# A change to a kernel

A Trainium2 kernel in raw Bass. Each change is traced through the code before it is run; then its result is given, and at the end why.

## The inputs

From the reference program:

~~~python
kernel_name = 'mk_adaln_ffn_d2_seqx_r4_bd91c2'
~~~

The reference program's inputs, by name, type and shape:

~~~text
x: float32 [128, 64, 1024]
cond_128: float32 [128, 128]
fside_S_0: float32 [64]
L0_cond_W0: float32 [128, 128]
L0_cond_b0: float32 [128]
L0_cond_W1: float32 [128, 128]
L0_cond_b1: float32 [128]
L0_cond_W2: float32 [128, 8]
L0_cond_b2: float32 [8]
L0_cond_weight: float32 [8, 64, 64, 1]
L0_cond_bias_k: float32 [8, 64]
L0_ffn_W_base: float32 [1024, 1024]
L0_ffn_b_base: float32 [1024]
L0_ffn_W_gate: float32 [8, 1024]
L0_ffn_W_thr: float32 [1, 1024]
L0_ffn_b_thr: float32 [1]
L0_ffn_A: float32 [8, 16, 1024]
L0_ffn_B: float32 [8, 1024, 16]
L1_cond_weight: float32 [64, 16, 9]
L1_cond_c_weight: float32 [64, 128]
L1_ffn_gate_w: float32 [8, 1024]
L1_ffn_base_w: float32 [1024, 1024]
L1_ffn_base_b: float32 [1024]
L1_ffn_lora_A: float32 [8, 16, 1024]
L1_ffn_lora_B: float32 [8, 1024, 16]
~~~

## The kernel

This version passes the check below. Parts that the changes do not touch are left out, as marked.

~~~python
import concourse.bass as bass
from concourse import mybir
from contextlib import ExitStack
F32 = mybir.dt.float32
F32R = mybir.dt.float32r
U32 = mybir.dt.uint32
ALU = mybir.AluOpType
ACT = mybir.ActivationFunctionType
AX = mybir.AxisListType
P = 128
C = 64
H = 1024
KT = H // P
HB = 512
E_, R_ = 8, 16
ER = E_ * R_
NAG = (ER + E_ + 2, ER + E_)
G, GC = 4, 16
TAPS, REACH = 9, 4
BR = 8
Q = H // BR
EIGHTHS = ((0, 3), (3, 6), (6, 8))
BANK0 = tuple(a * H // BR for a, _ in EIGHTHS)
UP_EIGHTHS = (0, 1, 2, 6, 3, 4, 5, 7)
BANKN = tuple((b - a) * H // BR for a, b in EIGHTHS)
NW = H + NAG[0]
BG = P // GC
SHIFT_ROWS = ((0, 112), (112, P - 1))
SHIFTS = 16 * len(SHIFT_ROWS)
STORE0 = 16 * (1 + BG)
# ... lines 31 to 39 stand in the diff
NC = 4
CH = H // NC
def bcast(ap, axis, n):
    v = ap.unsqueeze(axis)
    shape = list(v.shape)
    shape[axis] = n
    return v.broadcast_to(shape)
def build(nc, x, condw, condr, mixw, l0w, l0b, l0B, convw, l1w, l1b, l1B, out):
    NT = x.shape[0]
    STEPS = NT // P
    STORED0 = STORE0 * (STEPS // 2)
    x1 = nc.dram_tensor("x1_scratch", [NT, H], F32).ap()
# ... lines 52 to 54 left out
    with ExitStack() as ctx:
        def sb(name, shape, dt=F32):
            return ctx.enter_context(nc.sbuf_tensor(name, shape, dt))
        def sem(name):
            return ctx.enter_context(nc.semaphore(name))
        stage = sb("stage", [P, KT, NW])
        Whi, Wlo = sb("Whi", [P, KT, NW], F32R), sb("Wlo", [P, KT, NW], F32R)
        Bhi, Blo = sb("Bhi", [P, 2, H], F32R), sb("Blo", [P, 2, H], F32R)
        CT = sb("CT", [P, G, 2, 2, P], F32R)
        shifted = sb("shifted", [P, 2, HB])
        bias = sb("bias", [P, H])
        Xraw = sb("Xraw", [P, 2, H])
        Xhi, Xlo = sb("Xhi", [P, H], F32R), sb("Xlo", [P, H], F32R)
        Y = sb("Y", [P, H])
        Yhi, Ylo = sb("Yhi", [P, 2, H], F32R), sb("Ylo", [P, 2, H], F32R)
        res = sb("res", [P, 2, H])
        outb = sb("outb", [P, 2, H])
        row = sb("row", [P, 2, P])
        attb = sb("attb", [P, STEPS, MODES])
        mixbuf = sb("mixbuf", [P, 2, MODES * C])
        mixT, prod = (mixbuf[:, i, :].rearrange("p (k o) -> p k o", k=MODES) for i in range(2))
        side = mixbuf[:, :, :]
        agg = sb("agg", [P, C])
        M = sb("M", [P, 2, P], F32R)
# ... lines 79 to 90 left out
        diff, idxf, e2, s2, r2 = small[:, 1:2], small[:, 56:58], small[:, 58:59], small[:, 59:60], small[:, 60:61]
        hot2, hot12 = small[:, 24:32], small[:, 32:40]
        psB = ctx.enter_context(nc.psum_tensor("psB", [P, 6, HB], F32))
        psT = ctx.enter_context(nc.psum_tensor("psT", [P, 2, HB], F32))
        psG, psW = psB[:, 0, :], psB[:, 1, :]
# ... lines 96 to 101 stand in the diff
        conds = outb[:, 1, 0:condw.shape[1]]
        w0s, emb, w1s = (conds[:, k * P:(k + 1) * P] for k in range(3))
        w2s, cws = conds[:, 3 * P:3 * P + MODES], conds[:, 3 * P + MODES:3 * P + MODES + C]
        b0s, b1s = conds[:, 456:457], conds[:, 457:458]
        condrs = Y[:, 2 * P:2 * P + condr.shape[0] - MODES * C]
# ... lines 107 to 113 left out
        arow, crow = outb[0:STEPS, 1, 768:896], outb[0:STEPS, 1, 896:1024]
        flat = stage[:, KT - 2:KT, :].rearrange("p k n -> p (k n)")
        b1raw = flat[:, 0:H]
        craw = flat[:, H:H + G * 2 * P].rearrange("p (g w n) -> p g w n", g=G, w=2)
        b0raw = outb[:, 0, :]
        cond_in, condr_in, mix_in = sem("cond_in"), sem("condr_in"), sem("mix_in")
        b0_in, bias_in = sem("b0_in"), sem("bias_in")
        w_in = [sem(f"w_in{k}") for k in range(KT)]
        l1s_in, conv_zero, conv_in = sem("l1s_in"), sem("conv_zero"), sem("conv_in")
        ident_zero, consts = sem("ident_zero"), sem("consts")
        mm_cond, act_cond, dve_cond = sem("mm_cond"), sem("act_cond"), sem("dve_cond")
        diag_zero, diag_in = sem("diag_zero"), sem("diag_in")
        row_copied, att_copied = sem("row_copied"), sem("att_copied")
        cond_out, att_in = sem("cond_out"), sem("att_in")
        w_hi, w_lo, w_loP = sem("w_hi"), sem("w_lo"), sem("w_loP")
        s_hi, s_lo, s_loP = sem("s_hi"), sem("s_lo"), sem("s_loP")
        base_tile = sem("base_tile")
        x_loaded = [sem(f"x_loaded{p}") for p in range(2)]
        g_loaded = [sem(f"g_loaded{p}") for p in range(2)]
        r_loaded = [sem(f"r_loaded{p}") for p in range(2)]
        row_loaded = [sem(f"row_loaded{p}") for p in range(2)]
        stored = [sem(f"stored{p}") for p in range(2)]
        side_zero, side_out, side_in, y_sum = sem("side_zero"), sem("side_out"), [sem(f"side_in{h}") for h in range(2)], sem("y_sum")
        x_hi, x_lo = sem("x_hi"), sem("x_lo")
        prod_ready, agg_ready, m_hi, m_lo = sem("prod_ready"), sem("agg_ready"), sem("m_hi"), sem("m_lo")
        mixed, y_part, y_chunk, yhi_half, ylo_half = sem("mixed"), sem("y_part"), sem("y_chunk"), sem("yhi_half"), sem("ylo_half")
        base_done, ag_copied = sem("base_done"), sem("ag_copied")
        nmax_ready, exp_ready, gate0 = sem("nmax_ready"), sem("exp_ready"), sem("gate0")
        m8_ready, diff_ready, exp2_ready, gate1 = sem("m8_ready"), sem("diff_ready"), sem("exp2_ready"), sem("gate1")
        hw_ready, tr_done, ht_hi, ht_lo = sem("hw_ready"), sem("tr_done"), sem("ht_hi"), sem("ht_lo")
        wts_ready, up_done = sem("wts_ready"), sem("up_done")
        res_ready, rest_added, o_done = sem("res_ready"), sem("rest_added"), sem("o_done")
        def as_f32(ap):
            return ap.bitcast(F32)
        def run(eng, step):
# ... lines 149 to 152 left out
            for lay in range(2):
                first = lay * STEPS
                for n in range(PEELED[lay]):
                    peeled(first + n)
                with eng.Fori((first + PEELED[lay]) // 2, (first + STEPS) // 2 - 1) as j:
                    step(j, 0, lay, lay, lay, lay)
                    step(j, 1, lay, lay, lay, lay)
                peeled(first + STEPS - 2)
                peeled(first + STEPS - 1)
        def before(j, par):
            return (j, 0) if par else (j - 1, 1)
        def after(j, par):
            return (j + 1, 0) if par else (j, 1)
        block = ctx.enter_context(nc.Block())
        @block.sync
# ... lines 168 to 174 stand in the diff
                sp.dma_start(row[:, par, :], rows[layer, bass.ds(n - layer * STEPS, 1), :].rearrange("a t -> (a t)")
                             .partition_broadcast(P)).then_inc(row_loaded[par], 16)
            sp.dma_start(conds, condw).then_inc(cond_in, 16)
            sp.dma_start(Xraw[:, 0, 0:H], x[0:P, :]).then_inc(x_loaded[0], 16)
# ... lines 179 to 190 stand in the diff
            sp.dma_start(rows[0], arow).then_inc(cond_out, 16)
            sp.dma_start(rows[1], crow).then_inc(cond_out, 16)
            sp.wait_ge(cond_out, 48)
            for a in range(2):
                sp.dma_start(attb[a * C:(a + 1) * C, :, :].rearrange("p s k -> p (s k)"),
                             atts[a].rearrange("s k -> (s k)").partition_broadcast(C)).then_inc(att_in, 16)
            def conv_weights(rs):
                for r in rs:
                    to = craw[r * GC:(r + 1) * GC, :, :, :].rearrange("p g w (t o) -> p g w t o", o=GC)
                    t0, t1 = max(0, r - REACH), min(BR, r + REACH + 1)
                    u0 = t0 + REACH - r
                    sp.dma_start(to[:, :, 0, t0:t1, :], convw[:, :, u0:u0 + t1 - t0, :]).then_inc(conv_in, 16)
                    if r < REACH:
                        t0, t1, u0 = r + REACH, BR, 0
# ... lines 205 to 221 stand in the diff
                    for h in range(2):
# ... lines 223 to 244 stand in the diff
            def shift(j, par, h):
                m = 2 * j + par - STEPS
                sp.wait_ge(side_out, NC * m + NC)
                if isinstance(m, int) and m == 0:
                    sp.wait_ge(side_zero, 1)
                for p0, p1 in SHIFT_ROWS:
                    here, there = slice(p0, p1), slice(p0 + 1, p1 + 1)
                    src, dst = (there, here) if h else (here, there)
                    sp.dma_start(shifted[dst, h, :], side[src, h, :]).then_inc(side_in[h], 16)
            def store(j, par, layer):
                n = 2 * j + par
                sp.wait_ge(o_done, n + 1)
                to = x1 if layer == 0 else out
                sp.dma_start(to[bass.ds((n - layer * STEPS) * P, P), :], outb[:, par, :]).then_inc(stored[par], 16)
# ... lines 259 to 268 left out
        def _(pool):
# ... lines 270 to 272 left out
            pool.affine_select(out=ident[:, :], in_=ident[:, :], compare_op=ALU.not_equal, fill=1.0, base=0,
                               pattern=[[-1, P]], channel_multiplier=1).then_inc(consts, 1)
            for e in range(E_):
                last = pool.memset(iota[:, e:e + 1], float(e))
# ... lines 277 to 283 stand in the diff
                pieces = PIECES if layer == 0 else 1
                for i in range(pieces):
                    piece = slice(i * w // pieces, (i + 1) * w // pieces)
                    last = pool.tensor_tensor(Wlo[:, k, piece], stage[:, k, piece], as_f32(Whi[:, k, piece]),
                                              ALU.subtract)
                last.then_inc(w_loP, 1)
            def low_x(j, par, layer):
                n = 2 * j + par
                w = H // PIECES
# ... lines 293 to 304 stand in the diff
                    pool.wait_ge(x_loaded[par], 16 * (j + 1))
                    if not (isinstance(j, int) and j == 0):
                        pool.wait_ge(o_done, n - 1)
# ... lines 308 to 314 stand in the diff
                    if isinstance(j, int) and n == STEPS:
                        pool.wait_ge(bias_in, 32)
                    pool.wait_ge(r_loaded[par], 16 * (j - STEPS // 2 + 1))
                    for i in range(PIECES):
                        piece = slice(i * H // PIECES, (i + 1) * H // PIECES)
                        last = pool.tensor_tensor(res[:, par, piece], res[:, par, piece], bias[:, piece], ALU.add)
                    last.then_inc(res_ready, 1)
            pool.wait_ge(bias_in, 16)
            residual(0, 0, 0)
            pool.wait_ge(mm_cond, 10)
            pool.wait_ge(cond_out, 48)
            residual(0, 1, 0)
            def step(j, par, lay0, lay, lay1, lay2):
                n = 2 * j + par
# ... lines 329 to 335 stand in the diff
                        split_lo(k, 1)
                if lay1 is not None and not (isinstance(j, int) and n == 0):
                    residual(*after(j, par), lay1)
                if isinstance(j, int) and n == 1:
                    pool.wait_ge(w_hi, KT)
                    pool.wait_ge(w_lo, len(LOW_W[0]))
# ... lines 342 to 347 stand in the diff
                    pool.tensor_tensor(CT[:, :, 1, :, :], craw, as_f32(CT[:, :, 0, :, :]), ALU.subtract)\
                        .then_inc(s_loP, 1)
# ... lines 350 to 362 stand in the diff
                    act.wait_ge(x_loaded[par], 16 * (j + 1))
                else:
# ... lines 365 to 371 stand in the diff
                nc.scalar.copy(M[C:P, 0, C:P], agg[C:P, :]).then_inc(m_hi, 1)
            def split_y(j, par, layer, halves):
                n = 2 * j + par
                if 0 in halves and not (isinstance(j, int) and j == 0):
                    act.wait_ge(base_done, n - 1)
                for h in halves:
                    if layer == 0:
                        act.wait_ge(y_chunk, NC * n + 2 * h + 2)
                    else:
                        act.wait_ge(y_sum, 2 * (n - STEPS) + h + 1)
                    nc.scalar.copy(Yhi[:, par, h * HB:(h + 1) * HB], Y[:, h * HB:(h + 1) * HB])\
                        .then_inc(yhi_half, 1)
            def copy_side(j, par, chunks):
                m = 2 * j + par - STEPS
                for c in chunks:
                    act.wait_ge(y_chunk, NC * (m + STEPS) + c + 1)
# ... lines 388 to 392 left out
                    bank = psT[:, c % 2, :].rearrange("p (b s t o) -> p b s t o", b=2, s=2, t=BR)
                    to = side.rearrange("p h (t b o) -> p b (h t) o", t=REACH, b=BG)
                    nc.scalar.copy(to[:, 2 * c:2 * c + 2], bank[:, :, 1]).then_inc(side_out, 1)
            def split_w(k, layer):
                act.wait_ge(w_in[k], 16 * (layer + 1))
                if layer:
                    if k < KT - 1:
                        act.wait_ge(base_tile, k + 1)
                    else:
                        act.wait_ge(base_done, STEPS)
                w = H + NAG[layer]
                nc.scalar.copy(Whi[:, k, 0:w], stage[:, k, 0:w]).then_inc(w_hi, 1)
            act.wait_ge(mm_cond, 1)
            nc.scalar.activation(h0, psG[:, 0:P], ACT.Gelu, bias=b0s).then_inc(act_cond, 1)
            act.wait_ge(mm_cond, 3)
            nc.scalar.activation(h1, psW[:, 0:P], ACT.Gelu, bias=b1s).then_inc(act_cond, 1)
            act.wait_ge(dve_cond, 2)
            for a in range(2):
                nc.scalar.activation(ex[:, a, :], lg[:, a, :], ACT.Exp, bias=nmx2[:, a:a + 1],
                                     accum_out=sum2[:, a:a + 1]).then_inc(act_cond, 1)
            high_x(0, 0, 0)
            act.wait_ge(consts, 3)
# ... lines 415 to 427 stand in the diff
            def step(j, par, lay0, lay, lay1, lay2):
                n = 2 * j + par
                last_of_0 = isinstance(j, int) and n == STEPS - 1
                if lay0 is not None:
                    weigh(*before(j, par), lay0)
                if lay1 == 0:
                    split_y(*after(j, par), 0, range(0, 1))
                    if lay2 is not None:
                        high_x(j + 1, par, lay2)
                    if lay0 is not None:
                        high_ht(*before(j, par))
                    split_y(*after(j, par), 0, range(1, 2))
# ... lines 440 to 488 left out
        def _(dve):
            def mixing_matrix(n):
                nc.vector.tensor_tensor(prod, mixT, bcast(attv(n), 2, C), ALU.mult)\
                    .then_inc(prod_ready, 1)
                dve.wait_ge(prod_ready, n + 1)
                if not (isinstance(n, int) and n == 0):
                    dve.wait_ge(m_hi, n)
                nc.vector.tensor_reduce(agg[:, :], prod.rearrange("p k o -> p o k"), AX.X, ALU.add)\
                    .then_inc(agg_ready, 1)
            def low_m(n):
                dve.wait_ge(agg_ready, n + 1)
                dve.wait_ge(m_hi, n + 1)
                nc.vector.tensor_tensor(M[0:C, 1, 0:C], agg[0:C, :], as_f32(M[0:C, 0, 0:C]), ALU.subtract)
                nc.vector.tensor_tensor(M[C:P, 1, C:P], agg[C:P, :], as_f32(M[C:P, 0, C:P]), ALU.subtract)\
                    .then_inc(m_lo, 1)
            def attv(n):
                if isinstance(n, int):
                    return att1 if n == 1 else attb[:, n, :]
                return attb[:, bass.ds(n, 1), :].rearrange("p a k -> p (a k)")
            def evacuate_y(j, par, layer, chunks):
                n = 2 * j + par
                if 0 in chunks and isinstance(n, int) and n < 2:
                    dve.wait_ge(row_copied, n + 1)
                elif 0 in chunks:
                    dve.wait_ge(row_loaded[par], 16 * j)
                for c in chunks:
                    h = c // 2
# ... lines 516 to 526 stand in the diff
                        y = Y[:, :].rearrange("p (t b o) -> p b t o", t=BR, b=BG)[:, 2 * c:2 * c + 2]
                        add = bcast(row[:, par, c * 2 * GC:(c + 1) * 2 * GC].rearrange("p (b o) -> p b o", b=2), 2, BR)
                        nc.vector.tensor_tensor(y, bank[:, :, 0], add, ALU.add).then_inc(y_chunk, 1)
            def add_shifted(j, par, h):
                m = 2 * j + par - STEPS
                dve.wait_ge(side_in[h], SHIFTS * (m + 1))
                dve.wait_ge(y_chunk, NC * (m + STEPS) + NC)
                y = Y[:, h * HB:(h + 1) * HB]
                nc.vector.tensor_tensor(y, shifted[:, h, :], y, ALU.add).then_inc(y_sum, 1)
            def split_y(j, par, layer, halves):
                n = 2 * j + par
                for h in halves:
                    dve.wait_ge(yhi_half, 2 * n + h + 1)
                    nc.vector.tensor_tensor(Ylo[:, par, h * HB:(h + 1) * HB], Y[:, h * HB:(h + 1) * HB],
                                            as_f32(Yhi[:, par, h * HB:(h + 1) * HB]), ALU.subtract)\
                        .then_inc(ylo_half, 1)
            def split_w(k, layer):
                dve.wait_ge(w_hi, KT * layer + k + 1)
                w = H + NAG[layer]
                nc.vector.tensor_tensor(Wlo[:, k, 0:w], stage[:, k, 0:w], as_f32(Whi[:, k, 0:w]), ALU.subtract)\
                    .then_inc(w_lo, 1)
# ... lines 548 to 553 left out
            def emit(j, par, layer):
# ... lines 555 to 560 left out
                to = outb[:, par, :].rearrange("p (r q) -> p r q" if layer == 0 else "p (q r) -> p r q", r=BR)
                for b, (r0, r1) in enumerate(EIGHTHS):
# ... lines 563 to 568 left out
                    last = nc.vector.tensor_tensor(
# ... lines 570 to 578 left out
            nc.vector.tensor_tensor(crow.rearrange("p (a o) -> p a o", a=2),
                                    psT[0:STEPS, 0, 0:P].rearrange("p (a o) -> p a o", a=2),
                                    bcast(cbs, 1, 2), ALU.add).then_inc(dve_cond, 1)
# ... lines 582 to 585 left out
            nc.vector.tensor_tensor(att, ex, bcast(rec2, 2, MODES), ALU.mult).then_inc(dve_cond, 1)
            dve.wait_ge(mix_in, 32)
            dve.wait_ge(mm_cond, 5)
            nc.vector.tensor_tensor(prod, mixT, bcast(att_banks[0], 2, C), ALU.mult).then_inc(prod_ready, 1)
            dve.wait_ge(mm_cond, 6)
            nc.vector.tensor_copy(att_turned, att_turned_bank).then_inc(dve_cond, 1)
            dve.wait_ge(prod_ready, 1)
            nc.vector.tensor_reduce(agg[:, :], prod.rearrange("p k o -> p o k"), AX.X, ALU.add).then_inc(agg_ready, 1)
            dve.wait_ge(mm_cond, 8)
# ... lines 595 to 613 stand in the diff
                nc.vector.tensor_reduce(nmax, logits, AX.X, ALU.max, negate=True).then_inc(nmax_ready, 1)
                dve.wait_ge(exp_ready, n + 1)
                nc.vector.tensor_scalar(den[:, 1:2], texp, 1.0, 8.0, ALU.add, ALU.mult).then_inc(gate0, 1)
                dve.wait_ge(gate0, g + 1)
                nc.vector.reciprocal(rec, den).then_inc(gate0, 1)
                dve.wait_ge(gate0, g + 2)
                nc.vector.tensor_scalar(adapted, eg, rec[:, 0:1], rec[:, 1:2], ALU.mult, ALU.subtract)\
                    .then_inc(gate0, 1)
                dve.wait_ge(gate0, g + 3)
                nc.vector.tensor_scalar(wrelu, adapted, 0.0, 0.0, ALU.max, ALU.add, accum_out=wsum).then_inc(gate0, 1)
                dve.wait_ge(gate0, g + 4)
                nc.vector.scalar_tensor_tensor(guard, wsum, 0.0, wsum, ALU.is_equal, ALU.add).then_inc(gate0, 1)
# ... lines 626 to 648 left out
            def weigh(j, par, layer):
                n = 2 * j + par
                w = NAG[layer]
                bank = psB[:, 3 * par + 2, BANKN[2]:BANKN[2] + w]
                dve.wait_ge(base_done, n + 1)
                nc.vector.tensor_copy(ag[:, 0:w], bank).then_inc(ag_copied, 1)
                (gates0 if layer == 0 else gates1)(j, par, bank[:, ER:ER + E_]).then_inc(wts_ready, 1)
# ... lines 656 to 659 left out
                nc.vector.tensor_tensor(hw[:, :].rearrange("p (e r) -> p e r", e=E_),
                                        ag[:, 0:ER].rearrange("p (e r) -> p e r", e=E_),
                                        bcast(wts, 2, R_), ALU.mult).then_inc(hw_ready, 1)
            def low_ht(j, par):
                n = 2 * j + par
                dve.wait_ge(ht_hi, n + 1)
                nc.vector.tensor_tensor(HTlo[:, :], turned(par), as_f32(HThi[:, :]), ALU.subtract).then_inc(ht_lo, 1)
            def step(j, par, lay0, lay, lay1, lay2):
                n = 2 * j + par
                last_of_0 = isinstance(j, int) and n == STEPS - 1
                if lay0 is not None:
                    weigh(*before(j, par), lay0)
# ... lines 672 to 686 stand in the diff
                    split_y(*after(j, par), 0, range(0, 1))
                    evacuate_y(*after(j, par), 0, range(3, NC))
                    if lay0 is not None:
                        low_ht(*before(j, par))
                        add_rest(*before(j, par))
                    split_y(*after(j, par), 0, range(1, 2))
                    if lay2 == 0:
                        low_m(n + 2)
                    if lay0 is not None:
                        emit(*before(j, par), lay0)
                elif last_of_0:
# ... lines 698 to 731 left out
        def _(pe):
            mm = nc.tensor.matmul
            def mix(j, par, layer, c):
                n = 2 * j + par
                if c == 0:
                    pe.wait_ge(x_hi, n + 1)
                    pe.wait_ge(x_lo, n + 1)
                    if layer == 0:
                        pe.wait_ge(m_hi, n + 1)
                        pe.wait_ge(m_lo, n + 1)
                    elif isinstance(j, int) and n == STEPS:
                        pe.wait_ge(s_hi, 3)
                        pe.wait_ge(s_loP, 2)
                if layer == 1 and not (isinstance(j, int) and n == STEPS and c < 2):
                    pe.wait_ge(side_out, NC * (n - STEPS) + c - 1)
                elif not (isinstance(n, int) and n == 0 and c < 2):
                    pe.wait_ge(y_chunk, NC * n + c - 1)
                for t in range(2):
# ... lines 750 to 756 stand in the diff
                        hi, lo = (CT[:, k % G, s, :, :].rearrange("p w n -> p (w n)") for s in range(2))
                        mm(to, Xhi[:, xs], hi, start=True, stop=False)
                        mm(to, Xhi[:, xs], lo, start=False, stop=False)
                        last = mm(to, Xlo[:, xs], hi, start=False, stop=True)
                last.then_inc(mixed, 1)
            def base(j, par, layer, k, banks=range(3)):
                n = 2 * j + par
                if k % (KT // 2) == 0:
                    pe.wait_ge(yhi_half, 2 * n + 1 + 2 * k // KT)
# ... lines 766 to 772 stand in the diff
                yh, yl = Yhi[:, par, k * P:(k + 1) * P], Ylo[:, par, k * P:(k + 1) * P]
                for y, w in ((yh, Whi), (yh, Wlo), (yl, Whi)):
                    for b in banks:
                        cols = BANKN[b] + (NAG[layer] if b == 2 else 0)
                        last = mm(psB[:, 3 * par + b, 0:cols], y, w[:, k, BANK0[b]:BANK0[b] + cols],
                                  start=(k == 0 and y is yh and w is Whi), stop=(k == KT - 1 and y is yl))
                if isinstance(j, int) and n == STEPS - 1 and k < KT - 1:
                    last.then_inc(base_tile, 1)
                if k == KT - 1 and 2 in banks:
                    last.then_inc(base_done, 1)
            def turn(j, par):
# ... lines 784 to 787 left out
                mm(turned(par), hw[:, :], ident[:, :], start=True, stop=True, is_transpose=True).then_inc(tr_done, 1)
            def up(j, par, layer, banks=range(2)):
# ... lines 790 to 795 left out
                for y, w in ((HThi, Bhi), (HThi, Blo), (HTlo, Bhi)):
                    for b in banks:
                        last = mm(psB[:, 3 * par + b, :], y[:, :], w[:, layer, b * HB:(b + 1) * HB],
                                  start=False, stop=(y is HTlo), skip_group_check=True)
                last.then_inc(up_done, 1)
            pe.wait_ge(cond_in, 16)
            mm(psG[:, 0:P], w0s, emb, start=True, stop=True).then_inc(mm_cond, 1)
            for a in range(2):
                last = mm(psT[0:STEPS, 0, a * C:(a + 1) * C], emb[:, a * STEPS:(a + 1) * STEPS], cws,
                          start=True, stop=True)
            last.then_inc(mm_cond, 1)
            pe.wait_ge(act_cond, 1)
            mm(psW[:, 0:P], w1s, h0, start=True, stop=True).then_inc(mm_cond, 1)
            pe.wait_ge(act_cond, 2)
            for a in range(2):
                last = mm(psG[0:STEPS, 128 + a * E_:128 + (a + 1) * E_], h1[:, a * STEPS:(a + 1) * STEPS], w2s,
                          start=True, stop=True)
            last.then_inc(mm_cond, 1)
            pe.wait_ge(consts, 3)
# ... lines 815 to 821 stand in the diff
            def spread_att(n):
                for a in range(2):
                    last = mm(att_banks[n][a * C:(a + 1) * C, :], one_tile(n, C), att[:, a, :], start=True, stop=True)
                last.then_inc(mm_cond, 1)
            spread_att(0)
            mm(att_turned_bank, att_flat, ident[0:STEPS, 0:STEPS], start=True, stop=True).then_inc(mm_cond, 1)
            spread_att(1)
            pe.wait_ge(diag_in, 32)
# ... lines 830 to 845 stand in the diff
                    turn(*before(j, par))
                    for k in range(2):
                        base(j, par, lay, k, (0,))
                    up(*before(j, par), lay0)
                    for k in range(2, KT):
                        base(j, par, lay, k, (0,))
                    turn(j, par)
                    for k in range(2):
                        base(j, par, lay, k, (1,))
                    up(j, par, lay, (0,))
                    for k in range(2, KT):
# ... lines 857 to 863 stand in the diff
                        turn(*before(j, par))
                    for c in range(NC):
                        if k == mix_after[c] and lay1 is not None:
                            mix(*after(j, par), lay1, c)
                    if k == UP_AFTER[lay] and lay0 is not None:
# ... lines 869 to 907 left out
~~~

## The check

Each version is built for the chip and then run in the instruction-level simulator with its race detector on. The run must end, and the outputs must be finite and agree with the reference within bounds. A version can fail by a data race, a semaphore race, a deadlock, NaN or inf, wrong values, a read of memory that it has not written, or a refusal by the build. The simulator fills memory that was never written with NaN and refuses most reads of bytes that still belong to an earlier tile.

## Change 1, to the kernel above

~~~diff
--- before.py
+++ after.py
@@ -31,9 +31,11 @@
 MODES = 8
 MIX_AFTER = (0, 1, 2, 3)
 CONV_AFTER = (0, 1, 2, 2)
-MIX_AFTER_FIRST = (3, 4, 5, 6)
-LOW_W = ((3, 4, 5, 6, 7), (0, 2, 4, 6))
-LOW_W_POOL = ((0, 1, 2), (1, 3, 5, 7))
+MIX_AFTER_FIRST = (5, 6, 7, 8)
+MIX_AFTER_SECOND = (1, 2, 3, 4)
+LOW_W = ((2, 3, 4, 5, 6, 7), (0, 2, 4, 6))
+LOW_W_POOL = ((0, 1), (1, 3, 5, 7))
+SUMMED = 2
 PEELED = (4, 2)
 TURN_AFTER, UP_AFTER = (4, 2), (5, 3)
 PIECES = 4
@@ -96,6 +98,8 @@
         att_banks, att_turned_bank = (psB[:, 3, 0:MODES], psB[:, 0, 256:256 + MODES]), psB[0:2 * MODES, 4, 0:STEPS]
         arow_bank, row_banks = psB[0:STEPS, 5, 0:P], (psB[:, 2, 0:P], psB[:, 1, 256:256 + P])
         unread = psB[:, 5, 256:256 + P]
+        def x_tile(j, par):
+            return shifted[:, :, :].rearrange("p h n -> p (h n)") if isinstance(j, int) and 2 * j + par == 2 else Xraw[:, par, :]
         def turned(par):
             return psB[:, 3 * par + 2, BANKN[2]:BANKN[2] + P]
         h0, h1 = Y[:, 0:P], Y[:, P:2 * P]
@@ -168,7 +172,9 @@
         def _(sp):
             def load_x(j, par, layer):
                 n = 2 * j + par
-                if layer == 0:
+                if isinstance(j, int) and n == 2:
+                    pass
+                elif layer == 0:
                     sp.dma_start(Xraw[:, par, 0:H], x[bass.ds(n * P, P), :]).then_inc(x_loaded[par], 16)
                 else:
                     sp.dma_start(Xraw[:, par, :], x1b[bass.ds((n - STEPS) * P, P), :]).then_inc(g_loaded[par], 16)
@@ -179,12 +185,12 @@
             def load_w(ks):
                 for k in ks:
                     sp.dma_start(stage[:, k, 0:NW - 1], l0w[k * P:(k + 1) * P, :]).then_inc(w_in[k], 16)
-            load_w(range(0, 3))
-            sp.dma_start(bias[:, :], l0b.partition_broadcast(P)).then_inc(bias_in, 16)
-            load_w(range(3, 4))
+            load_w(range(0, 4))
             sp.dma_start(Xraw[:, 1, 0:H], x[P:2 * P, :]).then_inc(x_loaded[1], 16)
             load_w(range(4, KT))
+            sp.dma_start(x_tile(1, 0), x[2 * P:3 * P, :]).then_inc(x_loaded[0], 16)
             sp.dma_start(b0raw, l0B).then_inc(b0_in, 16)
+            sp.dma_start(bias[:, :], l0b.partition_broadcast(P)).then_inc(bias_in, 16)
             sp.wait_ge(dve_cond, 6)
             sp.dma_start(atts.rearrange("a s k -> s a k"), att).then_inc(cond_out, 16)
             sp.wait_ge(dve_cond, 8)
@@ -205,17 +211,35 @@
                     else:
                         t0, t1, u0 = 0, r - REACH + 1, BR + REACH - r
                     sp.dma_start(to[:, :, 1, t0:t1, :], convw[:, :, u0:u0 + t1 - t0, :]).then_inc(conv_in, 16)
+            def l1_weights(ks):
+                for k in ks:
+                    sp.dma_start(stage[:, k, 0:H + NAG[1]], l1w.rearrange("(p k) n -> p k n", p=P)[:, k, :])\
+                        .then_inc(w_in[k], 16)
             def step(j, par, lay0, lay, lay1, lay2):
                 n = 2 * j + par
                 if lay2 is not None:
-                    sp.wait_ge(x_hi, n + 1)
-                    sp.wait_ge(x_lo, n + 1)
-                    if lay == 0:
-                        sp.wait_ge(res_ready, n + 1)
+                    if not (isinstance(j, int) and n == 0):
+                        sp.wait_ge(x_hi, n + 1)
+                        sp.wait_ge(x_lo, n + 1)
+                        if lay == 0:
+                            sp.wait_ge(res_ready, n + 1)
                     sp.wait_ge(y_chunk, NC * n + NC)
                     if lay2 == 1:
                         sp.wait_ge(stored[par], STORE0 * (j - STEPS // 2 + 2))
                     load_x(j + 1, par, lay2)
+                if isinstance(j, int) and n == 2:
+                    sp.wait_ge(w_hi, KT)
+                    sp.wait_ge(w_lo, len(LOW_W[0]))
+                    sp.wait_ge(w_loP, len(LOW_W_POOL[0]))
+                    sp.dma_start(b1raw, l1B).then_inc(l1s_in, 16)
+                    sp.wait_ge(conv_zero, 1)
+                    conv_weights(range(0, BR // 2))
+                if isinstance(j, int) and n == 3:
+                    conv_weights(range(BR // 2, BR))
+                if isinstance(j, int) and n == STEPS - 2:
+                    sp.wait_ge(s_hi, 3)
+                    sp.wait_ge(s_loP, 2)
+                    l1_weights(range(KT - 2, KT))
                 if isinstance(j, int) and n == STEPS - 1:
                     sp.dma_start(bias[:, :], l1b.partition_broadcast(P)).then_inc(bias_in, 16)
                 if lay1 == 1:
@@ -223,22 +247,8 @@
                         shift(*after(j, par), h)
                 if lay0 is not None:
                     store(*before(j, par), lay0)
-                if isinstance(j, int) and n == 1:
-                    sp.wait_ge(w_hi, KT)
-                    sp.wait_ge(w_lo, len(LOW_W[0]))
-                    sp.wait_ge(w_loP, len(LOW_W_POOL[0]))
-                    sp.dma_start(b1raw, l1B).then_inc(l1s_in, 16)
-                    sp.wait_ge(conv_zero, 1)
-                    conv_weights(range(BR // 2))
-                if isinstance(j, int) and n == 2:
-                    conv_weights(range(BR // 2, BR))
-                if isinstance(j, int) and n in (3, STEPS - 2):
-                    if n > 3:
-                        sp.wait_ge(s_hi, 3)
-                        sp.wait_ge(s_loP, 2)
-                    for k in range(0, KT // 2) if n == 3 else range(KT // 2, KT):
-                        sp.dma_start(stage[:, k, 0:H + NAG[1]], l1w.rearrange("(p k) n -> p k n", p=P)[:, k, :])\
-                            .then_inc(w_in[k], 16)
+                if isinstance(j, int) and n == 3:
+                    l1_weights(range(0, KT - 2))
                 if lay1 == 1:
                     sp.dma_start(res[:, 1 - par, :], x1[bass.ds((n + 1 - STEPS) * P, P), :])\
                         .then_inc(r_loaded[1 - par], 16)
@@ -277,7 +287,6 @@
             last.then_inc(consts, 1)
             pool.memset(as_f32(M[:, :, :]), 0.0)
             pool.memset(stage[:, :, NW - 1:NW], 0.0).then_inc(consts, 1)
-            pool.memset(shifted[:, :, :], 0.0).then_inc(side_zero, 1)
             def split_lo(k, layer):
                 pool.wait_ge(w_hi, KT * layer + k + 1)
                 w = H + NAG[layer]
@@ -293,12 +302,14 @@
                 pool.wait_ge(x_hi, n + 1)
                 for i in range(PIECES):
                     piece = slice(i * w, (i + 1) * w)
-                    last = pool.tensor_tensor(Xlo[:, piece], Xraw[:, par, piece], as_f32(Xhi[:, piece]), ALU.subtract)
+                    last = pool.tensor_tensor(Xlo[:, piece], x_tile(j, par)[:, piece], as_f32(Xhi[:, piece]), ALU.subtract)
                 last.then_inc(x_lo, 1)
             low_x(0, 0, 0)
-            for k in LOW_W_POOL[0]:
-                split_lo(k, 0)
+            pool.wait_ge(ylo_half, 1)
+            split_lo(0, 0)
             low_x(0, 1, 0)
+            split_lo(1, 0)
+            low_x(1, 0, 0)
             def residual(j, par, layer):
                 n = 2 * j + par
                 if layer == 0:
@@ -308,7 +319,7 @@
                     for i in range(PIECES):
                         r = slice(i * BR // PIECES, (i + 1) * BR // PIECES)
                         last = pool.tensor_tensor(res[:, par, :].rearrange("p (r q) -> p r q", r=BR)[:, r, :],
-                                                  Xraw[:, par, 0:H].rearrange("p (q r) -> p r q", r=BR)[:, r, :],
+                                                  x_tile(j, par).rearrange("p (q r) -> p r q", r=BR)[:, r, :],
                                                   bias[:, :].rearrange("p (r q) -> p r q", r=BR)[:, r, :], ALU.add)
                     last.then_inc(res_ready, 1)
                 else:
@@ -329,7 +340,7 @@
                 if isinstance(j, int) and n == STEPS - 1:
                     for k in range(1, KT // 2, 2):
                         split_lo(k, 1)
-                if lay2 is not None:
+                if lay2 is not None and not (isinstance(j, int) and n == 0):
                     low_x(j + 1, par, lay2)
                 if isinstance(j, int) and n == STEPS - 1:
                     for k in range(KT // 2 + 1, KT, 2):
@@ -342,6 +353,7 @@
                     pool.wait_ge(w_loP, len(LOW_W_POOL[0]))
                     pool.memset(craw, 0.0).then_inc(conv_zero, 1)
                 if isinstance(j, int) and n == 3:
+                    pool.memset(shifted[:, :, :], 0.0).then_inc(side_zero, 1)
                     pool.wait_ge(s_hi, 2)
                     pool.tensor_tensor(Blo[:, 1, :], b1raw, as_f32(Bhi[:, 1, :]), ALU.subtract).then_inc(s_loP, 1)
                     pool.wait_ge(s_hi, 3)
@@ -350,13 +362,13 @@
             run(pool, step)
         @block.scalar
         def _(act):
+            for a in range(2):
+                act.dma_start(mixT[a * C:(a + 1) * C, :, :], mixw).then_inc(mix_in, 16)
             act.dma_start(condrs, condr[MODES * C:].partition_broadcast(P)).then_inc(condr_in, 16)
             act.wait_ge(diag_zero, 1)
             for a in range(2):
                 act.dma_start(bias_diag[a * MODES:(a + 1) * MODES, a * C:(a + 1) * C],
                               condr[0:MODES * C].rearrange("(k o) -> k o", k=MODES)).then_inc(diag_in, 16)
-            for a in range(2):
-                act.dma_start(mixT[a * C:(a + 1) * C, :, :], mixw).then_inc(mix_in, 16)
             def high_x(j, par, layer):
                 n = 2 * j + par
                 if layer == 0:
@@ -365,7 +377,7 @@
                     act.wait_ge(g_loaded[par], 16 * (j - STEPS // 2 + 1))
                 if not (isinstance(n, int) and n == 0):
                     act.wait_ge(mixed, NC * n)
-                nc.scalar.copy(Xhi[:, :], Xraw[:, par, :]).then_inc(x_hi, 1)
+                nc.scalar.copy(Xhi[:, :], x_tile(j, par)).then_inc(x_hi, 1)
             def high_m(n):
                 act.wait_ge(agg_ready, n + 1)
                 nc.scalar.copy(M[0:C, 0, 0:C], agg[0:C, :])
@@ -415,13 +427,15 @@
             for k in range(2):
                 split_w(k, 0)
             high_m(0)
-            for k in range(2, 4):
+            split_y(0, 0, 0, range(0, 1))
+            split_w(2, 0)
+            split_y(0, 0, 0, range(1, 2))
+            split_w(3, 0)
+            high_x(0, 1, 0)
+            for k in range(4, 6):
                 split_w(k, 0)
-            split_y(0, 0, 0, range(2))
-            high_x(0, 1, 0)
-            split_w(4, 0)
             high_m(1)
-            for k in range(5, KT):
+            for k in range(6, KT):
                 split_w(k, 0)
             act.wait_ge(b0_in, 16)
             nc.scalar.copy(Bhi[:, 0, :], b0raw).then_inc(s_hi, 1)
@@ -516,11 +530,15 @@
                     dve.wait_ge(mixed, NC * n + c + 1)
                     if not (isinstance(n, int) and n == 0):
                         dve.wait_ge(yhi_half, 2 * n + (h - 1 if layer == 0 else 0))
-                    if layer == 0:
+                    if layer == 0 and isinstance(n, int) and n < SUMMED:
+                        bank = psT[:, c % 2, :].rearrange("p (b s n) -> p b s n", b=2, s=2)
+                        y = Y[:, c * CH:(c + 1) * CH].rearrange("p (b n) -> p b n", b=2)
+                        nc.vector.tensor_tensor(y, bank[:, :, 0, :], bcast(row[:, par, :], 1, 2), ALU.add).then_inc(y_chunk, 1)
+                    elif layer == 0:
                         bank = psT[:, c % 2, :].rearrange("p (b s n) -> p b s n", b=2, s=2)
                         y = Y[:, c * CH:(c + 1) * CH].rearrange("p (b n) -> p b n", b=2)
                         nc.vector.tensor_tensor(y, bank[:, :, 0, :], bcast(row[:, par, :], 1, 2), ALU.add).then_inc(y_part, 1)
-                        dve.wait_ge(y_part, NC * n + c + 1)
+                        dve.wait_ge(y_part, NC * (n - SUMMED) + c + 1)
                         nc.vector.tensor_tensor(y, bank[:, :, 1, :], y, ALU.add).then_inc(y_chunk, 1)
                     else:
                         bank = psT[:, c % 2, :].rearrange("p (b s t o) -> p b s t o", b=2, s=2, t=BR)
@@ -595,19 +613,20 @@
             nc.vector.tensor_copy(arow, arow_bank).then_inc(dve_cond, 1)
             nc.vector.tensor_copy(att1, att_banks[1]).then_inc(att_copied, 1)
             low_m(0)
-            for n in range(2):
+            def copy_row(n):
                 dve.wait_ge(mm_cond, 9 + n)
                 nc.vector.tensor_copy(row[:, n, :], row_banks[n]).then_inc(row_copied, 1)
+            copy_row(0)
             evacuate_y(0, 0, 0, range(2))
             split_y(0, 0, 0, range(1))
             evacuate_y(0, 0, 0, range(2, NC))
             split_y(0, 0, 0, range(1, 2))
+            copy_row(1)
             dve.wait_ge(att_copied, 1)
             mixing_matrix(1)
+            split_w(2, 0)
+            low_m(1)
             split_w(3, 0)
-            low_m(1)
-            for k in range(4, 6):
-                split_w(k, 0)
             def gates0(j, par, logits):
                 n = 2 * j + par
                 g = 6 * n
@@ -672,15 +691,21 @@
                 if isinstance(j, int) and n == 1:
                     dve.wait_ge(s_hi, 1)
                     nc.vector.tensor_tensor(Blo[:, 0, :], b0raw, as_f32(Bhi[:, 0, :]), ALU.subtract).then_inc(s_lo, 1)
-                if lay1 == 0:
-                    if isinstance(j, int) and n == 0:
-                        evacuate_y(0, 1, 0, range(0, 1))
-                        split_w(6, 0)
-                        evacuate_y(0, 1, 0, range(1, 2))
-                        split_w(7, 0)
-                        dve.wait_ge(att_in, 32)
-                    else:
-                        evacuate_y(*after(j, par), 0, range(0, 2))
+                if isinstance(j, int) and n == 0:
+                    evacuate_y(0, 1, 0, range(0, 2))
+                    split_w(4, 0)
+                    evacuate_y(0, 1, 0, range(2, 3))
+                    split_y(0, 1, 0, range(0, 1))
+                    split_w(5, 0)
+                    evacuate_y(0, 1, 0, range(3, NC))
+                    split_w(6, 0)
+                    split_y(0, 1, 0, range(1, 2))
+                    split_w(7, 0)
+                    dve.wait_ge(att_in, 32)
+                    mixing_matrix(2)
+                    low_m(2)
+                elif lay1 == 0:
+                    evacuate_y(*after(j, par), 0, range(0, 2))
                     if lay2 == 0:
                         mixing_matrix(n + 2)
                     evacuate_y(*after(j, par), 0, range(2, 3))
@@ -750,7 +775,11 @@
                     to = psT[:, c % 2, t * 2 * P:(t + 1) * 2 * P]
                     k = 2 * c + t
                     xs = slice(k * P, (k + 1) * P)
-                    if layer == 0:
+                    if layer == 0 and isinstance(n, int) and n < SUMMED:
+                        mm(to[:, 0:P], Xhi[:, xs], M[:, 0, :], start=True, stop=False)
+                        mm(to[:, 0:P], Xhi[:, xs], M[:, 1, :], start=False, stop=False)
+                        last = mm(to[:, 0:P], Xlo[:, xs], M[:, 0, :], start=False, stop=True)
+                    elif layer == 0:
                         mm(to, Xhi[:, xs], M[:, :, :].rearrange("p s n -> p (s n)"), start=True, stop=False)
                         last = mm(to[:, 0:P], Xlo[:, xs], M[:, 0, :], start=False, stop=True)
                     else:
@@ -766,7 +795,7 @@
                     pe.wait_ge(ylo_half, 2 * n + 1 + 2 * k // KT)
                 if k == 0 and not (isinstance(j, int) and j == 0):
                     pe.wait_ge(o_done, n - 1)
-                if isinstance(j, int) and n in (0, STEPS):
+                if isinstance(j, int) and n == STEPS:
                     pe.wait_ge(w_hi, KT * layer + k + 1)
                     sem, order = (w_lo, LOW_W) if k in LOW_W[layer] else (w_loP, LOW_W_POOL)
                     pe.wait_ge(sem, layer * len(order[0]) + order[layer].index(k) + 1)
@@ -815,7 +844,7 @@
             def keep_busy(times):
                 for _ in range(times):
                     mm(unread, ident[:, :], ident[:, :], start=True, stop=True)
-            keep_busy(4)
+            keep_busy(3)
             pe.wait_ge(dve_cond, 6)
             def one_tile(n, cols):
                 return ident[0:STEPS, n:n + 1].broadcast_to([STEPS, cols])
@@ -830,16 +859,40 @@
             pe.wait_ge(dve_cond, 7)
             mm(arow_bank, att_turned, bias_diag, start=True, stop=True).then_inc(mm_cond, 1)
             pe.wait_ge(dve_cond, 8)
-            for n in range(2):
-                mm(row_banks[n], one_tile(n, P), arow, start=True, stop=True).then_inc(mm_cond, 1)
-            keep_busy(5)
+            mm(row_banks[0], one_tile(0, P), arow, start=True, stop=True).then_inc(mm_cond, 1)
+            keep_busy(1)
             for c in range(NC):
                 mix(0, 0, 0, c)
-                if c:
-                    keep_busy(1)
+            mm(row_banks[1], one_tile(1, P), arow, start=True, stop=True).then_inc(mm_cond, 1)
             keep_busy(2)
+            def first_base(k, low):
+                if not low:
+                    if k % (KT // 2) == 0:
+                        pe.wait_ge(yhi_half, 1 + 2 * k // KT)
+                        pe.wait_ge(ylo_half, 1 + 2 * k // KT)
+                    pe.wait_ge(w_hi, k + 1)
+                elif k in LOW_W[0]:
+                    pe.wait_ge(w_lo, LOW_W[0].index(k) + 1)
+                else:
+                    pe.wait_ge(w_loP, LOW_W_POOL[0].index(k) + 1)
+                yh, yl = Yhi[:, 0, k * P:(k + 1) * P], Ylo[:, 0, k * P:(k + 1) * P]
+                for y, w in ((yh, Wlo),) if low else ((yh, Whi), (yl, Whi)):
+                    for b in range(3):
+                        cols = BANKN[b] + (NAG[0] if b == 2 else 0)
+                        last = mm(psB[:, b, 0:cols], y, w[:, k, BANK0[b]:BANK0[b] + cols],
+                                  start=(k == 0 and y is yh and not low), stop=(k == KT - 1 and low))
+                if low and k == KT - 1:
+                    last.then_inc(base_done, 1)
             def step(j, par, lay0, lay, lay1, lay2):
-                first = isinstance(j, int) and j == 0 and par == 0
+                n = 2 * j + par
+                if isinstance(j, int) and n == 0:
+                    for k in range(2 * KT):
+                        first_base(k % KT, k >= KT)
+                        for c in range(NC):
+                            if k == MIX_AFTER_FIRST[c]:
+                                mix(0, 1, 0, c)
+                    return
+                second = isinstance(j, int) and n == 1
                 if lay1 is None:
                     for k in range(KT):
                         base(j, par, lay, k, (2,))
@@ -857,7 +910,7 @@
                         base(j, par, lay, k, (1,))
                     up(j, par, lay, (1,))
                     return
-                mix_after = MIX_AFTER_FIRST if first else CONV_AFTER if lay1 == 1 else MIX_AFTER
+                mix_after = MIX_AFTER_SECOND if second else CONV_AFTER if lay1 == 1 else MIX_AFTER
                 for k in range(KT):
                     base(j, par, lay, k)
                     if k == TURN_AFTER[lay] and lay0 is not None:
~~~

### Trace

1. The diff in order.
- Constants: MIX_AFTER_FIRST (5,6,7,8), MIX_AFTER_SECOND, LOW_W with 6 first-layer tiles, LOW_W_POOL with 2, SUMMED = 2.
- `x_tile`: tile n = 2 lives in `shifted` instead of `Xraw[:, 0]`.
- SP: `load_x` skips n = 2. An early DMA fills `x_tile(1, 0)` and increments `x_loaded[0]`. The bias load moves later, and the l1B, conv and l1w loads move between steps.
- Pool: the memset of `shifted` moves to n = 3. `low_x` and `split_lo` are reordered, and `low_x` and `residual` read `x_tile`.
- ACT: mixw DMAs come first, and the prologue order of `split_w`, `split_y` and `high_x` changes.
- DVE: one-pass evacuation for n < 2, `y_part` rebased, `copy_row(1)` moved after `split_y`, new step 0.
- PE: summed mix for n < 2, `row_banks[1]` matmul after the mixes, `first_base` over psB banks 0 to 2, new mix positions at n = 1.

2. Constants. DVE splits 2,3 in the prologue and 4,5,6,7 in step 0, so `w_lo` reaches 6 = len(LOW_W[0]), in list order. Pool splits 0 and 1, so `w_loP` reaches 2. Layer 1 waits count on from 6 and 2 and use the same lengths. The counts agree.

3. `y_part`. Tiles 0 and 1 no longer increment it. At n = 2, c = 0 the wait is 4*(2-2)+0+1 = 1, which is the first increment. At n = 3, c = 3 it is 8, after eight increments. This closes.

4. Who writes and reads tile 2 in `shifted`? The shape is 2*HB = 1024 = H columns, so it fits. The readers are `high_x(1,0)`, `low_x(1,0)` (after `x_hi` 3) and `residual(1,0)` at Pool step 1. The memset comes in Pool's step 3, behind `residual`'s wait for `x_loaded[0]` 48; SP issues that load after `res_ready` 3, which covers both Pool reads, and the ACT read is covered by `x_hi` 3. `shift` at m = 0 still waits `side_zero` 1. The bytes are ordered.

5. What does `x_loaded[0]` count? SP issues `sp.dma_start(Xraw[:, 0, 0:H], x[0:P, :]).then_inc(x_loaded[0], 16)`. It then issues the weight loads and the x[P:2P] load, and next `sp.dma_start(x_tile(1, 0), x[2 * P:3 * P, :]).then_inc(x_loaded[0], 16)`. No wait stands between them; the first wait afterwards is `sp.wait_ge(dve_cond, 6)`. For n = 0 the consumers wait `x_loaded[par], 16 * (j + 1)` = 16, and for n = 2 they wait 32. Can increments of the second DMA help meet the wait for 16? The Trainium skill, on DMA bandwidth and descriptors, states that a DMA's 16 counts arrive from engines finishing independently, that completion is not FIFO per issuing engine, and that two DMAs in flight sharing one semaphore can satisfy a wait before the first has landed. Up to 15 counts of tile 0 plus one of tile 2 reach 16 while part of `Xraw[:, 0]` is missing.

6. Does anything close step 5? Before the change, the n = 2 load came from SP's step 0, after `sp.wait_ge(x_hi, 1)`, `sp.wait_ge(x_lo, 1)` and the `res_ready` wait. Those waits put tile 0's `x_loaded[0]` wait ahead of the next increment. The early issue has none of them. The wait in ACT's `high_x(0,0,0)` is therefore unordered with the second increment. The other partial counts printed are different: each `w_in[k]` has its own semaphore and `cond_out` is awaited at its full 48. This is a semaphore race on every schedule.

7. `x_loaded[0]` later: tile 4 loads in SP step 2, after `x_hi` 3 and `res_ready` 3, and its wait is 48. `x_loaded[1]` still gets one DMA at a time. Only the first pair is exposed.

8. PE prologue. `row_banks[1]` is `psB[:, 1, 256:384]`. The matmul into it follows mix(0,0,0,3) and increments `mm_cond` to 10. Then `first_base(0, False)` runs mm into `psB[:, b, 0:cols]` for b = 1, where cols = BANKN[1] = 3*128 = 384, so columns 256 to 383 are overwritten with start=True. Has DVE copied the row by then? PE waits `yhi_half` 1, `ylo_half` 1 and `w_hi` 1. DVE's order is `copy_row(0)`, evacuate 0 and 1, `split_y` half 0 (ylo_half 1), evacuate 2 and 3, `split_y` half 1 (ylo_half 2), and only then `copy_row(1)`. So `ylo_half` 1 says nothing of the copy.

9. Does another wait order it? `row_copied` is awaited only by DVE itself in `evacuate_y`. Even `ylo_half` 2 at k = 4 precedes the copy. The old loop copied both rows ahead of `evacuate_y(0, 0, 0, range(2))`, so `ylo_half` 1 covered them. Now the PE write and the DVE read of psB bank 1 are unordered: a second fault, a data race and a bank conflict. `row_banks[0]` in bank 2 is copied first and is covered.

10. Deadlock check in the prologue. Pool waits `ylo_half` 1, then splits tile 0. `low_x(0,1)` waits `x_hi` 2, which needs `mixed` 4, and that is available. `low_x(1,0)` waits `x_hi` 3, which needs `mixed` 8. The last mix stands after k = 8 and needs `w_loP` 1, already given, and `y_chunk` 6, which is DVE's chunk 1. No cycle appears. SP skips `res_ready` at n = 0 and waits only for `y_chunk` 4.

11. Matrix M for tile 2: DVE's `low_m(2)` waits `m_hi` 3. ACT's `high_x(1,0)` waits `mixed` 8; where `high_m(2)` stands in ACT's step is left out. The printed lines show no fault.

12. Moved SP loads. At n = 2 `b1raw` and `craw` occupy flat 0:1024 and 1024:2048 of tiles 6 and 7, after `w_hi` 8, `w_lo` 6 and `w_loP` 2. At n = 3 l1w fills tiles 0 to 5 only. Tiles 6 and 7 wait `s_hi` 3 and `s_loP` 2 at STEPS-2. These close.

13. Summed mix: three matmuls, start=True on the first and stop=True on the last, fill `to[:, 0:P]`. The one-pass evacuation reads only s = 0, so nothing stale is read.

14. Two faults remain, both independent of timing luck in an ordering check. The `x_loaded[0]` one is met first: its wait for 16 guards the very first X tile, and the second DMA is issued before SP's first wait. The psB bank 1 race comes later, once tile 0 has been mixed and split. The forecast is a semaphore race, with the bank 1 data race as the alternative.

Verdict before the run: it fails with a semaphore race (chance of passing: 4 in 100).

### Result

The version failed with a semaphore race.

~~~text
SemaphoreRace: Activation (I-792) waits for semaphore $134 x_loaded0 >= 16, which can be met by SP (I-53) (incremented it to 16) and also by SP (I-63) (incremented it to 32): on hardware the wait may pass after either.
~~~

## Trying a fix

Steps 5 and 6 found it: I-792 is a wait on `x_loaded0` for tile 0's 16, I-53 loads tile 0, and I-63, reaching 32, loads `x_tile(1, 0)`. The bank 1 race of steps 8 and 9 is mended too.

~~~diff
--- before.py
+++ after.py
@@ -189,4 +189,5 @@
             sp.dma_start(Xraw[:, 1, 0:H], x[P:2 * P, :]).then_inc(x_loaded[1], 16)
             load_w(range(4, KT))
+            sp.wait_ge(x_loaded[0], 16)
             sp.dma_start(x_tile(1, 0), x[2 * P:3 * P, :]).then_inc(x_loaded[0], 16)
             sp.dma_start(b0raw, l0B).then_inc(b0_in, 16)
@@ -866,4 +867,5 @@
             mm(row_banks[1], one_tile(1, P), arow, start=True, stop=True).then_inc(mm_cond, 1)
             keep_busy(2)
+            pe.wait_ge(row_copied, 2)
             def first_base(k, low):
                 if not low:
~~~

The second load now follows all 16 counts of the first, so no wait for 16 can count it, and tile 2 is still loaded early. PE overwrites bank 1 only after both row copies; DVE reaches the second copy using only mixes and splits that need no `first_base`, so no cycle arises. The counts stay as they were. The risk is a further fault in the reordered steps or in left-out lines. Chance of passing: 82 in 100.

The patched version passed the check.

The run confirms that the patched version passes the check; it was not run on a chip. No run tested the `row_copied` hunk alone. The patch cures the race but gives up overlap: SP holds tile 2, `b0raw` and `bias` until tile 0 lands, and PE holds all of `first_base`, though only its bank 1 matmuls need the row copy. Another semaphore for tile 2 would remove the need for the SP wait, and `pe.wait_ge(row_copied, 2)` placed ahead of the first bank 1 matmul alone would hold less of `first_base`.

## Why change 1 failed

The deciding rule is that a DMA increment still in flight, which a wait did not count but which can help meet it, is safe only when it is ordered after that wait, or after the increments that the wait counted. The message shows the rule broken. The Trainium skill's page on DMA bandwidth and descriptors gives its ground: a DMA's counts come from engines that finish independently. On a chip, part of `Xraw[:, 0]` could be read stale (not run), by the same page. Before the change, the consumer waits ahead of the n = 2 load gave that order.

The trace in hindsight. The forecast was right. Steps 5 and 6 decided it. The second fault, steps 8 and 9 on `row_banks[1]` in psB bank 1, was never reported by a run; the patched version orders it with a wait for both row copies. Step 11 rested on left-out lines.

To carry over. When a DMA load is hoisted past the waits that stood before it, check that its increments are still ordered after each lower wait on the same semaphore, or after the increments which that wait counts. Any of three arrangements serves: keep the later load behind the consumers' lower waits, wait for the earlier load's full count before issuing the later one, or give the later load its own semaphore and recount every later threshold.
